# A change to a kernel

A Trainium2 kernel in Tile. Each change is traced through the code before it is run; then its result is given, and at the end why.

## The inputs

From the reference program:

~~~python
kernel_name = 'mk_adj_resnorm_d2_adj_256_fabafa'
def setup_inputs(seed: int = 0):
    np.random.seed(seed)
    _w = jnp.asarray
    def _rec_inputs():
        import jax
        import jax.numpy as jnp
        _gk = jax.random.key(seed)
        x = -0.0002928 + 1 * jax.random.normal(jax.random.fold_in(_gk, 1), (16, 1024, 256), jnp.float32)
        _a = jax.random.bernoulli(jax.random.fold_in(_gk, 2), 0.03125, (1024, 1024))
        _a = jnp.logical_or(_a, jnp.swapaxes(_a, -1, -2))
        _a = jnp.logical_or(_a, jnp.eye(1024, dtype=bool))
        _af = _a.astype(jnp.float32)
        _af = _af * jax.random.uniform(jax.random.fold_in(_gk, 3), (1024, 1024), jnp.float32, 0.05, 5.06092)
        adj = _af
        return x, adj
    x, adj = _rec_inputs()
    def _L0_gnn_setup():
        import jax, jax.numpy as jnp
        import numpy as np
        HEADS = 4
        key = jax.random.key(seed)
        k1, k2, k3 = jax.random.split(key, 3)
        B, N, C = (16, 1024, 256)
        x = jax.random.normal(k1, (B, N, C), dtype=jnp.float32)
        para = jnp.ones((1, C, 32, 32), dtype=jnp.float32)
        adj = jax.random.normal(k2, (N, N), dtype=jnp.float32)
        kv_w = jax.random.normal(k3, (C, 2 * C), dtype=jnp.float32) * 0.02
        return {'x': x, 'para': para, 'adj': adj, 'kv_w': kv_w}
    _L0_gnn_all = _L0_gnn_setup()
    _L0_gnn_in = {k: v for k, v in _L0_gnn_all.items() if k in ('para', 'kv_w', )}
    del _L0_gnn_all
    def _L1_gnn_setup():
        import jax, jax.numpy as jnp
        import numpy as np
        EPS = 1e-05
        def _batchnorm(x, gamma, beta):
            mu = jnp.mean(x, axis=0)
            var = jnp.var(x, axis=0)
            return (x - mu) * jax.lax.rsqrt(var + EPS) * gamma + beta
        key = jax.random.key(seed)
        ks = jax.random.split(key, 4)
        b, n, d, h, o = (32, 2048, 256, 512, 256)
        features = jax.random.normal(ks[0], (b, n, d), dtype=jnp.float32)
        A = jax.random.uniform(ks[1], (n, n), dtype=jnp.float32)
        lim1 = float(np.sqrt(6.0 / (d + h)))
        W1 = jax.random.uniform(ks[2], (h, d), minval=-lim1, maxval=lim1, dtype=jnp.float32)
        b1 = jnp.zeros((h,), jnp.float32)
        lim2 = float(np.sqrt(6.0 / (h + o)))
        W2 = jax.random.uniform(ks[3], (o, h), minval=-lim2, maxval=lim2, dtype=jnp.float32)
        b2 = jnp.zeros((o,), jnp.float32)
        g1 = jnp.ones((h,), jnp.float32)
        be1 = jnp.zeros((h,), jnp.float32)
        g2 = jnp.ones((o,), jnp.float32)
        be2 = jnp.zeros((o,), jnp.float32)
        return {'features': features, 'A': A, 'W1': W1, 'b1': b1, 'g1': g1, 'be1': be1, 'W2': W2, 'b2': b2, 'g2': g2, 'be2': be2}
    _L1_gnn_all = _L1_gnn_setup()
    _L1_gnn_in = {k: v for k, v in _L1_gnn_all.items() if k in ('W1', 'b1', 'g1', 'be1', 'W2', 'b2', 'g2', 'be2', )}
    del _L1_gnn_all
    return {
        "x": x,
        "adj": adj,
        "L0_gnn_para": _L0_gnn_in["para"],
        "L0_gnn_kv_w": _L0_gnn_in["kv_w"],
        "L1_gnn_W1": _L1_gnn_in["W1"],
        "L1_gnn_b1": _L1_gnn_in["b1"],
        "L1_gnn_g1": _L1_gnn_in["g1"],
        "L1_gnn_be1": _L1_gnn_in["be1"],
        "L1_gnn_W2": _L1_gnn_in["W2"],
        "L1_gnn_b2": _L1_gnn_in["b2"],
        "L1_gnn_g2": _L1_gnn_in["g2"],
        "L1_gnn_be2": _L1_gnn_in["be2"],
    }
~~~

## The kernel

This version passes the check below. Parts that the changes do not touch are left out, as marked.

~~~python
import itertools
from contextlib import ExitStack
import numpy as np
import concourse.bass as bass
import concourse.tile as tile
from concourse import mybir
from concourse.masks import make_identity
from concourse._compat import with_exitstack
F32 = mybir.dt.float32
I32 = mybir.dt.int32
AF = mybir.ActivationFunctionType
ALU = mybir.AluOpType
# ... lines 13 to 15 left out
P = 128
HALF = 512
# ... lines 18 to 36 left out
):
    nc = tc.nc
    B, N, C = x.shape
    H = 4
    D = C // H
    NCH = N // P
    CC = C // P
# ... lines 44 to 49 left out
    ps_s = ctx.enter_context(tc.tile_pool(name="g_ps_s", bufs=2, space=PSUM))
# ... lines 51 to 53 left out
        return ps_s.tile([P, N], F32, tag="s", name=name)
    def tile_t(name):
        return ps_t.tile([P, HALF], F32, tag="t", name=name)
# ... lines 57 to 75 left out
        st = small.tile([P, NCH, 6], F32, tag="ln_st", name=f"st_{name}")
# ... lines 77 to 96 left out
    graph = ExitStack()
    adj_pool = graph.enter_context(tc.tile_pool(name="g_adj", bufs=1))
    adj_s = adj_pool.tile([P, NCH, N], F32, name="adj_s")
    with (
        tc.tile_pool(name="g_l0c", bufs=1) as l0c,
        tc.tile_pool(name="g_xp", bufs=3) as xp,
        tc.tile_pool(name="g_xTp", bufs=2) as xTp,
        tc.tile_pool(name="g_crp", bufs=1) as crp,
        tc.tile_pool(name="g_wgp", bufs=NCH) as wgp,
        tc.tile_pool(name="g_qkv", bufs=2) as qkv,
        tc.tile_pool(name="g_pp", bufs=3) as pp,
        tc.tile_pool(name="g_ptp", bufs=3) as ptp,
    ):
        para_s = l0c.tile([P, CC, N], F32, name="para_s")
        kvw_s = l0c.tile([P, CC, 2 * C], F32, name="kvw_s")
        st = {}
# ... lines 113 to 118 left out
        nc.sync.dma_start(kvw_s, kv_w.rearrange("(c p) k -> p c k", p=P))
        nc.sync.dma_start(para_s, para.rearrange("o (c p) i j -> p (o c) (i j)", p=P))
        load_columns()
        def prologue(b):
            s = st[b]
            xt = s["x"]
            steps = []
            def step(f, *a):
                steps.append((f, a))
            def begin():
                s["xT"] = xTp.tile([P, CC, N], F32, tag="xT", name=f"xT_{b}")
# ... lines 130 to 133 left out
            def transpose_x(c, half):
                pt = tile_t(f"pxT_{b}_{c}_{half}")
                for j in range(4):
                    nc.tensor.transpose(
                        pt[:, j * P : (j + 1) * P], xt[:, 4 * half + j, c * P : (c + 1) * P], ident
                    )
                nc.vector.tensor_copy(s["xT"][:, c, half * HALF : (half + 1) * HALF], pt)
            def row_means():
                ps = tile_s(f"pcr_{b}")
                for half in range(2):
                    hs = slice(half * HALF, (half + 1) * HALF)
                    for c in range(CC):
                        nc.tensor.matmul(
                            ps[:, hs], mean_w, s["xT"][:, c, hs], start=(c == 0), stop=(c == CC - 1)
                        )
                s["crow"] = crp.tile([P, N], F32, tag="crow", name=f"crow_{b}")
                nc.scalar.copy(s["crow"], ps)
            def weights(n):
                w = wgp.tile([P, N], F32, tag="wg", name=f"wg_{b}_{n}")
# ... lines 153 to 158 left out
            def graph_mm(c, part):
                if part == 0:
                    s["pg"] = tile_s(f"pg_{b}_{c}")
                    if c == 0:
                        s["qT"] = qkv.tile([P, CC, N], F32, tag="qT", name=f"qT_{b}")
                ps = s["pg"]
                for n in range(4 * part, 4 * part + 4):
                    for half in range(2):
                        hs = slice(half * HALF, (half + 1) * HALF)
# ... lines 168 to 171 left out
                if part == 1:
                    q = s["qT"][:, c, :]
# ... lines 174 to 177 left out
            def keys(kc):
                if kc == 0:
                    s["kT"] = qkv.tile([P, CC, N], F32, tag="kT", name=f"kT_{b}")
                ps = tile_s(f"pk_{b}_{kc}")
                for c in range(CC):
                    for half in range(2):
                        hs = slice(half * HALF, (half + 1) * HALF)
                        nc.tensor.matmul(
                            ps[:, hs], kvw_s[:, c, kc * P : (kc + 1) * P], s["xT"][:, c, hs],
                            start=(c == 0), stop=(c == CC - 1),
                        )
                nc.scalar.copy(s["kT"][:, kc, :], ps)
            def values(pair):
                if pair == 0:
                    s["v"] = qkv.tile([P, NCH, C], F32, tag="v", name=f"v_{b}")
                pt = tile_t(f"pv_{b}_{pair}")
                for j in range(2):
                    n = 2 * pair + j
                    for c in range(CC):
                        nc.tensor.matmul(
                            pt[:, j * C : (j + 1) * C], s["xT"][:, c, n * P : (n + 1) * P],
                            kvw_s[:, c, C : 2 * C], start=(c == 0), stop=(c == CC - 1),
                        )
                nc.vector.tensor_copy(
                    s["v"][:, 2 * pair : 2 * pair + 2, :].rearrange("p n c -> p (n c)"), pt
                )
            step(begin)
            for c in range(CC):
                for half in range(2):
                    step(transpose_x, c, half)
            step(row_means)
            for n in range(NCH):
                step(weights, n)
                if n % 2:
                    step(values, n // 2)
            for kc in range(CC):
                step(keys, kc)
            for c in range(CC):
                for part in range(2):
                    step(graph_mm, c, part)
            return steps
        units = [(b, h, n) for b in range(B) for h in range(H) for n in range(NCH)]
        A = {}
        def scores(i):
            b, h, n = units[i]
            r = slice((h % 2) * D, (h % 2) * D + D)
            qT, kT = st[b]["qT"], st[b]["kT"]
            ps = tile_s(f"ps_{i}")
            for half in range(2):
                hs = slice(half * HALF, (half + 1) * HALF)
                nc.tensor.matmul(
                    ps[:, hs], qT[r, h // 2, n * P : (n + 1) * P], kT[r, h // 2, hs],
# ... lines 230 to 239 left out
        def transpose_p(i):
            p = A[i]["p"]
            pT = ptp.tile([P, NCH, P], F32, tag="pT", name=f"pT_{i}")
            for half in range(2):
                pt = tile_t(f"ppT_{i}_{half}")
                for j in range(4):
                    m = 4 * half + j
                    nc.tensor.transpose(
                        pt[:, j * P : (j + 1) * P], p[:, m * P : (m + 1) * P], ident
                    )
                dst = pT[:, 4 * half : 4 * half + 4, :].rearrange("p a b -> p (a b)")
                if half == 0:
                    nc.vector.tensor_copy(dst, pt)
                else:
                    nc.scalar.copy(dst, pt)
            A[i]["pT"] = pT
        def outputs(i):
# ... lines 257 to 259 left out
            hs = slice(h * D, (h + 1) * D)
# ... lines 261 to 294 left out
    def transpose_weights(src, dst, rows, colsn, pool):
        t = pool.tile([P, rows // P, colsn], F32, name=f"wl_{rows}")
        nc.sync.dma_start(t, src.rearrange("(r p) c -> p r c", p=P))
        for c in range(colsn // P):
            pt = tile_t(f"pw_{rows}_{c}")
            for r in range(rows // P):
                nc.tensor.transpose(pt[:, r * P : (r + 1) * P], t[:, r, c * P : (c + 1) * P], ident)
            nc.vector.tensor_copy(dst[:, c, :], pt[:, :rows])
    bn1_st = const.tile([P, HC, 2 * B, 6], F32, name="bn1_st")
    bn2_st = const.tile([P, CC, 2 * B, 6], F32, name="bn2_st")
    with (
        tc.tile_pool(name="g_wl", bufs=1) as wl,
        tc.tile_pool(name="g_ah", bufs=1) as ah,
        tc.tile_pool(name="g_x1p", bufs=3) as x1p,
        tc.tile_pool(name="g_aggp", bufs=2) as aggp,
        tc.tile_pool(name="g_hp", bufs=2) as hp,
    ):
# ... lines 312 to 338 left out
        for m in range(NCH):
            for half in range(2):
                pt = tile_t(f"pah_{m}_{half}")
                for j in range(4):
                    nc.tensor.transpose(
                        pt[:, j * P : (j + 1) * P], adj_s[:, 4 * half + j, m * P : (m + 1) * P], ident
                    )
                nc.vector.tensor_scalar(
                    ahT[:, m, half * HALF : (half + 1) * HALF], pt, dinv[:, m : m + 1], None, ALU.mult
                )
        agg = {}
        def aggregate(b):
# ... lines 351 to 353 left out
            for c in range(CC):
                ps = tile_s(f"pagg_{b}_{c}")
                for m in range(NCH):
                    for half in range(2):
                        hs = slice(half * HALF, (half + 1) * HALF)
# ... lines 359 to 364 left out
        def linear1(b):
            t = agg.pop(b)
            ht = hp.tile([P, HC, N], F32, tag="h", name=f"hw_{b}")
            for k in range(HC):
                ps = tile_s(f"ph_{b}_{k}")
                for c in range(CC):
                    for half in range(2):
                        hs = slice(half * HALF, (half + 1) * HALF)
# ... lines 373 to 377 left out
                for half in range(2):
                    nc.vector.bn_stats(
                        bn1_st[:, k, 2 * b + half, :], ht[:, k, half * HALF : (half + 1) * HALF]
# ... lines 381 to 387 left out
    graph.close()
# ... lines 389 to 396 left out
    with tc.tile_pool(name="g_o2p", bufs=1) as o2p:
# ... lines 398 to 400 left out
        with tc.tile_pool(name="g_hl", bufs=3) as hl:
            mv1, sg1 = batchnorm_coeffs(bn1_st, cols["g1"], HC, "bn1")
            for b in range(B):
# ... lines 404 to 413 left out
                for c in range(CC):
                    ps = tile_s(f"po2_{b}_{c}")
                    for k in range(HC):
                        for half in range(2):
                            hs = slice(half * HALF, (half + 1) * HALF)
# ... lines 419 to 425 left out
                    for half in range(2):
                        nc.vector.bn_stats(
                            bn2_st[:, c, 2 * b + half, :],
                            o2T[b][:, c, half * HALF : (half + 1) * HALF],
                        )
        with tc.tile_pool(name="g_fin", bufs=4) as fin:
            mv2, sg2 = batchnorm_coeffs(bn2_st, cols["g2"], CC, "bn2")
            for b in range(B):
# ... lines 434 to 441 left out
                for pair in range(NCH // 2):
                    pt = tile_t(f"pf_{b}_{pair}")
                    for j in range(2):
                        n = 2 * pair + j
                        for c in range(CC):
                            nc.tensor.transpose(
                                pt[:, j * C + c * P : j * C + (c + 1) * P],
                                o2T[b][:, c, n * P : (n + 1) * P], ident,
                            )
                    xs = xt[:, 2 * pair : 2 * pair + 2, :].rearrange("p n c -> p (n c)")
                    nc.vector.tensor_add(xs, pt, xs)
# ... lines 453 to 472 left out
):
    nc = tc.nc
    B, N, C = x.shape
    H = 4
    D = C // H
    NCH = N // P
    CC = C // P
# ... lines 480 to 495 left out
    def tile_t(name):
        return psum["t"].tile([P, HALF], F32, tag="t", name=name)
    def tile_o(name):
        return psum["o"].tile([P, HALF], F32, tag="o", name=name)
# ... lines 500 to 504 left out
    den_d = [dram.tile([H, HALF], F32, tag=f"den_{g}", name=f"den_{g}") for g in range(2 * B)]
# ... lines 506 to 508 left out
    o_d = [
        dram.tile([NQ, SQ, HALF // SQ, SQ], F32, tag=f"o_{g}", name=f"o_{g}")
# ... lines 511 to 525 left out
        st = small.tile([P, NCH, 6], F32, tag="ln_st", name=f"st_{name}")
# ... lines 527 to 537 left out
        st = small.tile([P, NCH, 6], F32, tag="ln_st", name=f"st_{name}")
# ... lines 539 to 557 left out
    def products(name, bank, out, mm, temps, bias):
# ... lines 559 to 565 left out
        def p1():
            t["a"] = bank(f"a_{name}")
            mm(1, t["a"], True)
            t["p1"] = temps("p1", name)
            nc.scalar.copy(t["p1"], t["a"])
        def p6():
# ... lines 572 to 574 left out
            add(t["u2"], t["b"], t["p1"], up)
        def p2():
            mm(2, t["a"], False)
            if up is None:
                nc.scalar.copy(out[0], t["a"])
            else:
                nc.scalar.activation(out[0], t["a"], AF.Identity, bias=up)
        def p7():
            mm(7, t["b"], False)
            t["u3"] = temps("u3", name)
            add(t["u3"], t["b"], t["p1"], low)
        def p5():
# ... lines 587 to 589 left out
        def p4():
            mm(4, t["b"], False)
            add(out[2], t["b"], t["p1"], low)
        def p3():
            mm(3, t["c"], False)
            nc.vector.tensor_add(out[1], t["c"], t["u2"])
        return [p1, p6, p2, p7, p5, p4, p3]
# ... lines 597 to 606 left out
    H0, H1 = slice(0, HALF), slice(HALF, N)
    C0, C1 = slice(0, P), slice(P, C)
    M0, M1 = slice(0, NCH // 2), slice(NCH // 2, NCH)
# ... lines 610 to 619 left out
    graph = ExitStack()
    crp = graph.enter_context(tc.tile_pool(name="crp", bufs=1))
    wgp = graph.enter_context(tc.tile_pool(name="wgp", bufs=NCH))
    adjp = graph.enter_context(tc.tile_pool(name="adjp", bufs=1))
    xTp = graph.enter_context(tc.tile_pool(name="xTp", bufs=1))
# ... lines 625 to 627 left out
    with (
        tc.tile_pool(name="l0c", bufs=1) as l0c,
        tc.tile_pool(name="qkv", bufs=2) as qkv,
        tc.tile_pool(name="pp", bufs=4) as pp,
        tc.tile_pool(name="accp", bufs=2) as accp,
        tc.tile_pool(name="op", bufs=2) as op,
        tc.tile_pool(name="osp", bufs=1) as osp,
        tc.tile_pool(name="xsp", bufs=1) as xsp,
    ):
        adj_s = adjp.tile([P, NCH, N], F32, tag="adj", name="adj_s")
        para_s = pap.tile([P, CC, N], F32, tag="pa", name="para_s")
        kvw_s = l0c.tile([P, CC, 2 * C], F32, name="kvw_s")
        kvS = l0c.tile([P, 3, 2, P], F32, name="kvS")
        kvA = [
            [kvw_s[:, c, :].rearrange("p (t k q) -> p t k q", t=2, k=CC)[:, :, kc, :] for c in range(CC)]
            for kc in range(CC)
        ]
        def kv_weight_sums():
            (a11, a12), (a21, a22) = kvA
            s2, s3, s4 = (kvS[:, i] for i in range(3))
            nc.gpsimd.tensor_tensor(s3, a11, a21, ALU.subtract)
            nc.gpsimd.tensor_tensor(a21, a21, a22, ALU.add)
            nc.gpsimd.tensor_tensor(s2, a21, a11, ALU.subtract)
            nc.gpsimd.tensor_tensor(s4, a12, s2, ALU.subtract)
        st = {}
# ... lines 653 to 661 left out
        def load_squares(b, c):
            xs = st[b]["xS", c] = xsp.tile([P, N // SQ, SQ], F32, tag="xS", name=f"xS_{b}_{c}")
# ... lines 664 to 667 left out
        nc.sync.dma_start(kvw_s, kv_w.rearrange("(c p) k -> p c k", p=P))
# ... lines 669 to 682 left out
        def prologue(b):
            s = st[b]
            xt = s["x"]
            first, steps, side = [], [], []
            def step(f, *a):
                steps.append((f, a))
# ... lines 689 to 698 left out
            def transpose_x(c, half):
                if c == 0 and half == 0:
                    s["xT"] = xTp.tile([P, CC, N], F32, tag="xT", name=f"xT_{b}")
                pt = tile_t(f"pxT_{b}_{c}_{half}")
                for j in range(4):
                    nc.tensor.transpose(
                        pt[:, j * P : (j + 1) * P], xt[:, 4 * half + j, c * P : (c + 1) * P], ident
                    )
                nc.scalar.copy(s["xT"][:, c, half * HALF : (half + 1) * HALF], pt)
            def transpose_squares(c):
                if c == 0:
                    s["xT"] = xTp.tile([P, CC, N], F32, tag="xT", name=f"xT_{b}")
                nc.vector.transpose(
                    s["xT"][:, c, :], s["xS", c].rearrange("p j i -> p (j i)")
                )
            def weights_abs(n):
                w = wgp.tile([P, N], F32, tag="wg", name=f"wg_{b}_{n}")
# ... lines 716 to 732 left out
            def left_first():
# ... lines 734 to 742 left out
            def right(k):
# ... lines 744 to 751 left out
            def product(k, ps, start):
                S = s["S"]
                for i in KC:
                    left, right = {
                        1: (xt[:, i, C0], lo(i, H0)),
                        2: (xt[:, i + NCH // 2, C0], hi(i, H0)),
                        3: (S[:, 1, i], hi(i, H1)),
                        4: (xt[:, i + NCH // 2, C1], hi(i, H0)),
                        5: (S[:, 0, i], lo(i, H1)),
                        6: (S[:, 0, i], hi(i, H1)),
                        7: (S[:, 1, i], lo(i, H0)),
                    }[k]
                    nc.tensor.matmul(
                        ps, left, right, start=(start and i == 0), stop=(i == NCH // 2 - 1),
                        skip_group_check=True,
                    )
            def q_at(c, hs):
                return s["qT"][:, c, hs]
# ... lines 770 to 776 left out
            def p1():
                q_tile()
                pg["a"] = tile_t(f"pga_{b}")
                product(1, pg["a"], True)
                nc.scalar.copy(q_at(1, H0), pg["a"])
            def p3():
                pg["d"] = tile_t(f"pgd_{b}")
                product(3, pg["d"], True)
                nc.scalar.copy(q_at(0, H1), pg["d"])
            def p2():
                product(2, pg["a"], False)
                nc.vector.tensor_mul(q_at(0, H0), pg["a"], para_s[:, 0, H0])
                rectify(0, H0)
            def between(u):
                if u < 7:
                    right(u - 3)
                if u == 6:
                    nc.vector.tensor_add(q_at(0, H1), q_at(0, H1), q_at(1, H0))
                if u == 7:
                    left_third()
            def p6():
                pg["b"] = tile_t(f"pgb_{b}")
                product(6, pg["b"], True)
                nc.vector.tensor_add(q_at(0, H1), pg["b"], q_at(0, H1))
                left_last()
            def p7():
                product(7, pg["b"], False)
                nc.vector.tensor_add(q_at(1, H1), pg["b"], q_at(1, H0))
            def p5():
                pg["c"] = tile_t(f"pgc_{b}")
                product(5, pg["c"], True)
                for c in range(CC):
                    nc.vector.tensor_add(q_at(c, H1), pg["c"], q_at(c, H1))
                for c in range(CC):
                    weigh(c, H1)
            def p4():
                product(4, pg["b"], False)
                nc.vector.tensor_add(q_at(1, H0), pg["b"], q_at(1, H0))
                weigh(1, H0)
            def queries(c, hs, ps):
                q = s["qT"][:, c, hs]
                nc.vector.scalar_tensor_tensor(
                    q, ps, -scale, para_s[:, c, hs], op0=ALU.mult, op1=ALU.mult
                )
                nc.scalar.activation(q, q, AF.Relu)
            def graph_first(n):
# ... lines 823 to 829 stand in the diff
                            s["pg"][2 * c + half], xt[:, n, c * P : (c + 1) * P], s["wg", n][:, hs],
                            start=(n == 0), stop=(n == NCH - 1),
                        )
                if n == NCH - 1:
# ... lines 834 to 863 stand in the diff
                return s["qT"]
            kv = {}
            def kv_tiles():
                s["kT"] = qkv.tile([P, CC, N], F32, tag="kT", name=f"kT_{b}")
                s["v"] = qkv.tile([P, NCH, C], F32, tag="v", name=f"v_{b}")
                xT, T2 = s["xT"], q_tile()[:, 1, H1]
                kv["right"] = {
                    1: xT[:, 0, H0], 2: xT[:, 1, H0], 3: xT[:, 1, H1], 4: xT[:, 0, H1],
                    5: xT[:, 0, H1], 6: T2, 7: xT[:, 0, H0],
                }
                kv["left"] = {
                    1: kvA[0][0], 2: kvA[0][1], 3: kvS[:, 2], 4: kvA[1][1],
                    5: kvA[1][0], 6: kvS[:, 0], 7: kvS[:, 1],
                }
                for t in range(2):
                    for r in range(CC):
                        for half, hs in enumerate((H0, H1)):
                            kv["out", t, r, half] = (
                                s["v"][:, 4 * half : 4 * half + 4, r * P : (r + 1) * P] if t
                                else s["kT"][:, r, hs]
                            )
            def kv_sum(k):
                x11, x12, x21, x22 = (s["xT"][:, c, hs] for c in range(CC) for hs in (H0, H1))
                dst, one, two = {
                    1: (x12, x12, x11),
                    2: (q_tile()[:, 1, H1], x22, x12),
                    3: (x11, q_tile()[:, 1, H1], x11),
                    4: (x12, x21, q_tile()[:, 1, H1]),
                }[k]
                nc.vector.tensor_tensor(dst, one, two, ALU.subtract)
            def kv_mm(k, t, ps, start):
                left, right = kv["left"][k][:, t, :], kv["right"][k]
                if t == 0:
                    nc.tensor.matmul(ps, left, right, start=start, stop=True, skip_group_check=True)
                    return
                for n in range(4):
                    nc.tensor.matmul(
                        ps[:, n * P : (n + 1) * P], right[:, n * P : (n + 1) * P], left,
                        start=(start and n == 0), stop=(n == 3), skip_group_check=True,
                    )
            def kv_add(t, ps, dst, one):
                if t:
                    ps = ps.rearrange("p (n q) -> p n q", n=4)
                dst, one = kv["out", t, *dst], kv["out", t, *one]
                nc.vector.tensor_tensor(dst, ps, one, ALU.add)
            def kv_step(k, t):
                up0, up1, low0, low1 = (0, 0), (0, 1), (1, 0), (1, 1)
                if k == 1:
                    ps = tile_t(f"kva_{b}_{t}")
                    kv_mm(1, t, ps, True)
                    src = ps.rearrange("p (n q) -> p n q", n=4) if t else ps
                    nc.scalar.copy(kv["out", t, 0, 0], src)
                elif k == 6:
                    ps = tile_o(f"kvb_{b}_{t}")
                    kv_mm(6, t, ps, True)
                    kv_add(t, ps, low0, up0)
                elif k == 5:
                    ps = kv["c", t] = tile_s(f"kvc_{b}_{t}")[:, H0]
                    kv_mm(5, t, ps, True)
                    kv_add(t, ps, low1, low0)
                elif k == 7:
                    kv["d", t] = tile_t(f"kvd_{b}_{t}")
                    kv_mm(7, t, kv["d", t], True)
                    kv_add(t, kv["d", t], low1, low1)
                elif k == 3:
                    ps = kv["c", t]
                    kv_mm(3, t, ps, False)
                    kv_add(t, ps, up1, low0)
                elif k == 4:
                    kv_mm(4, t, kv["d", t], False)
                    kv_add(t, kv["d", t], low0, low0)
            def kv_last():
                ps = tile_s(f"kve_{b}")
                for t in range(2):
                    kv_mm(2, t, ps[:, (H0, H1)[t]], True)
                return [(kv_add, (t, ps[:, (H0, H1)[t]], (0, 0), (0, 0))) for t in range(2)]
            if b == 0:
                for i in range(2 * CC):
                    first.append((transpose_x, (i % 2, i // 2)))
                first.append((begin, ()))
# ... lines 944 to 952 stand in the diff
                for n in range(NCH):
                    side.append((weights_abs, (n,)))
                    side.append((weights_tanh, (n,)))
                    if n:
                        side.append((weights_adj, (n - 1,)))
                side.append((weights_adj, (NCH - 1,)))
            else:
                a, t, j = weights_abs, weights_tanh, weights_adj
                side += [(f, (n,)) for f, n in (
                    (a, 0), (t, 0), (a, 1), (j, 0), (t, 1), (a, 2), (t, 2), (a, 3),
# ... lines 963 to 973 stand in the diff
            (b, pr, qh, m) for b in range(B) for pr in range(PAIRS) for qh in range(2)
            for m in range(NCH)
        ]
        PER = PAIRS * 2 * NCH
        A = {}
        G = {}
        def scores(i):
            b, pr, qh, m = units[i]
            qT, kT = st[b]["qT"], st[b]["kT"]
            ps = tile_s(f"ps_{i}")
            for kh in range(2):
                for hd in range(2):
                    r = slice(hd * D, (hd + 1) * D)
                    ks = slice(m * P + kh * D, m * P + (kh + 1) * D)
                    nc.tensor.matmul(
                        ps[kh * D : (kh + 1) * D, hd * HALF : (hd + 1) * HALF], kT[r, pr, ks],
                        qT[r, pr, qh * HALF : (qh + 1) * HALF], start=True, stop=True,
                    )
            p = pp.tile([P, N], F32, tag="p", name=f"p_{i}")
            nc.scalar.activation(p, ps, AF.Exp)
            A[i] = p
        def outputs(i):
            b, pr, qh, m = units[i]
            s, p = st[b], A.pop(i)
            if m == 0:
                G[b, pr, qh] = {
                    "po": [tile_o(f"po_{i}_{kh}") for kh in range(2)],
                    "acc": accp.tile([P, N], F32, tag="acc", name=f"acc_{i}"),
                }
            g = G[b, pr, qh]
            for hd in range(2):
                h = 2 * pr + hd
                for kh in range(2):
                    r = slice(kh * D, (kh + 1) * D)
                    nc.tensor.matmul(
                        g["po"][kh][hd * D : (hd + 1) * D, :], s["v"][r, m, h * D : (h + 1) * D],
                        p[r, hd * HALF : (hd + 1) * HALF], start=(m == 0), stop=(m == NCH - 1),
# ... lines 1011 to 1020 left out
            if m == NCH - 1:
                k = (b * PAIRS + pr) * 2 + qh
                g["oT"] = op.tile([P, HALF], F32, tag="oT", name=f"oT_{k}")
                nc.scalar.copy(g["oT"], g["po"][0])
# ... lines 1025 to 1031 left out
        def squares(b, pr, qh):
            k = (b * PAIRS + pr) * 2 + qh
            oS = osp.tile([P, HALF], F32, tag="oS", name=f"oS_{k}")
# ... lines 1035 to 1044 left out
        def normalise(b, pr):
            k = b * PAIRS + pr
            last = k == B * PAIRS - 1
            den = tile_s("den_last")[:, H0] if last else tile_t(f"den_{k}")
            for i in range(4):
                nc.tensor.matmul(
                    den[i * 32 : (i + 1) * 32, :], ones[:, :32],
                    G[b, pr, i // 2]["acc"][:, (i % 2) * HALF : (i % 2 + 1) * HALF],
# ... lines 1053 to 1055 left out
            row = pool.tile([P, HALF], F32, tag=tag, name=f"drow_{k}")
            nc.scalar.copy(row, den)
            for i in range(4):
                nc.sync.dma_start(den_d[k][i : i + 1, :], row[i * 32 : i * 32 + 1, :])
            for qh in range(2):
                col = small.tile([P, 4, 2], F32, tag="dcol", name=f"dcol_{k}_{qh}")
# ... lines 1062 to 1067 left out
        def residual(b, pr, qh):
# ... lines 1069 to 1073 left out
            if pr == PAIRS - 1 and b < B - 2:
                o = g["o"].rearrange("p n q d -> p n (q d)")
                for n in range(4):
                    for h in range(2):
                        hs = slice(h * D, (h + 1) * D)
# ... lines 1079 to 1089 left out
            pt = tile_s(f"poT_{k}")[:, H0]
            for j in range(4):
                nc.tensor.transpose(
                    pt[:, j * P : (j + 1) * P], g["oT"][:, j * P : (j + 1) * P], ident
                )
            o = op.tile([P, 4, 2, D], F32, tag="o", name=f"o_{k}")
            nc.vector.tensor_mul(
                o, pt.rearrange("p (n h d) -> p n h d", h=2, d=D), r
# ... lines 1098 to 1103 left out
        def moments_x1(b, power, ns):
            s = st[b]
            xt, junk = s["x"], st[b + 2]["graph"]["q_tile"]()[:, 1, HALF + C :]
# ... lines 1107 to 1119 left out
            ns = slice(ns[0], ns[-1] + 1)
# ... lines 1121 to 1139 left out
        def run(fs, k):
            for f, a in fs[:k]:
                f(*a)
            del fs[:k]
# ... lines 1144 to 1148 left out
        def load_weights():
            t = xTp.tile([P, CC, N], F32, tag="xT", name="wl")
# ... lines 1151 to 1154 left out
        def transpose_weights(part):
            if part == 0:
# ... lines 1157 to 1159 left out
                for c in range(CC):
                    pt = tile_t(f"pw1_{c}")
                    for r in range(HC):
                        nc.tensor.transpose(
                            pt[:, r * P : (r + 1) * P], wl["w1"][:, r, c * P : (c + 1) * P], ident
                        )
                    nc.scalar.copy(wl["w1T"][:, c, :], pt)
                return
            for pair in range(HC // 2):
                pt = tile_t(f"pw2_{pair}")
                for j in range(2):
                    k = 2 * pair + j
                    for r in range(CC):
                        nc.tensor.transpose(
                            pt[:, j * C + r * P : j * C + (r + 1) * P],
                            wl["w2"][:, r, k * P : (k + 1) * P], ident,
                        )
                nc.scalar.copy(
                    wl["w2T"][:, 2 * pair : 2 * pair + 2, :].rearrange("p k c -> p (k c)"), pt
# ... lines 1179 to 1219 left out
        def adjacency_sums(i):
            if i == 0:
                aht["T"] = adjp.tile([P, 4, NCH // 2, HALF], F32, tag="adj", name="aT")
# ... lines 1223 to 1227 left out
        x1l = {}
        def load_x1l(b):
            x1l[b] = xp.tile([P, NCH, C], F32, tag="x", name=f"x1l_{b}")
            nc.sync.dma_start(x1l[b], x1_chunks[b])
        agg = {}
        def aggregate_first(m):
            if m == 0:
                agg[0] = xTp.tile([P, CC, N], F32, tag="xT", name="agg_0")
                agg["ps"] = [[tile(f"pagg_{i}") for i in range(2)] for tile in (tile_o, tile_t)]
            for c in (1, 0):
                for half, hs in enumerate((H0, H1)):
                    nc.tensor.matmul(
                        agg["ps"][c][half], x1l[0][:, m, c * P : (c + 1) * P], aht[m][:, hs],
                        start=(m == 0), stop=(m == NCH - 1),
                    )
            if m == NCH - 1:
                for c in (1, 0):
                    for half, hs in enumerate((H0, H1)):
                        nc.scalar.copy(agg[0][:, c, hs], agg["ps"][c][half])
        BURST = 2
        bursts = [range(i, i + BURST) for i in range(0, len(units), BURST)]
        PERB = PER // BURST
        with tc.manual_schedule(
            engines={
                mybir.EngineType.PE, mybir.EngineType.Activation, mybir.EngineType.DVE,
                mybir.EngineType.SP,
            }
        ):
            first, steps, side = prologue(0)
# ... lines 1257 to 1271 stand in the diff
                if n in (1, 5):
                    run(next_first, 1)
                if n == 5:
                    total(1)
                    total(2)
                if n == 1:
                    load_squares(1, 1)
                if n:
                    run(next_side, 3)
            tiles()
            for k in (1, 6, 5, 7, 3, 4):
                product(k, 0)
                product(k, 1)
                if k == 1:
                    total(3)
                elif k == 5:
                    total(4)
                run(next_side, 1 if k == 1 else 0)
            run(next_side, 99)
            full, sums, late = [], [], []
            rows_of = []
            def back(j):
                for i in bursts[j]:
                    outputs(i)
                b, pr, qh, m = units[bursts[j][-1]]
                if m == NCH - 1 and qh == 1:
                    sums.append((normalise, (b, pr)))
                    for q in range(2):
                        full.append((residual, (b, pr, q)))
# ... lines 1301 to 1330 left out
            for j in range(len(bursts)):
# ... lines 1332 to 1337 left out
                if u == 0:
                    steps, side = next_steps, next_side
# ... lines 1340 to 1361 left out
                elif u == 0:
                    if b == 0:
                        run(rows_of, 1)
                        run(side, 99)
                    else:
                        tiles, total, product, kv_last = st[b + 1]["graph"]["kv"]
                        tiles()
                        total(2)
                        for i, k in enumerate((1, 6, 5, 7, 3, 4)):
                            if i == 0:
                                run(side, 1)
                            product(k, 0)
                            product(k, 1)
                            if i == 0:
                                run(rows_of, 1)
                                run(side, 1)
                                total(3)
                            run(side, (1, 2, 2, 2, 1, 0)[i])
                            if i == 2:
                                total(4)
                elif u < 4:
                    if u == 1:
                        run(full, 2)
                    run(side, (None, 1, 2, 3)[u])
                    if u == 3:
                        st[b + 1]["graph"]["left_first"]()
                    if u > 1:
                        run(late, 1)
                elif u == 4:
                    gr = st[b + 1]["graph"]
                    p, kv_last = gr["p"], gr["kv"][3]
                    run(late, 1)
                    p[1]()
                    run(kv_last(), 2)
                    gr["right"](1)
# ... lines 1397 to 1399 left out
                elif u == 8:
                    gr = st[b + 1]["graph"]
# ... lines 1402 to 1410 left out
                    gr["right"](4)
                    p[5]()
                    p[4]()
                elif u < 8:
                    st[b + 1]["graph"]["between"](u)
                else:
# ... lines 1417 to 1427 left out
                    if u == 14 and b + 2 < B:
                        st[b + 2]["graph"]["kv"][1](1)
# ... lines 1430 to 1473 left out
    with (
        tc.tile_pool(name="ps4", bufs=4, space=PSUM) as ps4,
        tc.tile_pool(name="strt", bufs=1) as strt,
        tc.tile_pool(name="strs", bufs=2) as strs,
        tc.tile_pool(name="aggp", bufs=1) as aggp,
        tc.tile_pool(name="hp", bufs=2) as hp,
    ):
        banks = itertools.cycle(["s"] * 4 + ["t"] * 2 + ["o"] * 2)
        def bank(name):
            kind = next(banks)
            if kind == "s":
                return ps4.tile([P, HALF], F32, tag="bank", name=name)
            return {"t": tile_t, "o": tile_o}[kind](name)
        def temps(k):
            return lambda key, name: strt.tile([P, HALF], F32, tag=f"{key}{k}", name=f"{key}_{name}")
        bn1_st = strt.tile([P, HC, 2 * B, 6], F32, name="bn1_st")
        wS = strt.tile([P, 4, C], F32, name="wS")
        F0, F1 = slice(0, C), slice(C, FH)
# ... lines 1492 to 1499 left out
        def aggregate(b):
            pool, tag = (aggp, "agg") if b % 2 else (xTp, "xT")
            t = agg[b] = pool.tile([P, CC, N], F32, tag=tag, name=f"agg_{b}")
            xt, S, aT = x1l[b], x1S[b], aht["T"]
            def mm(k, ps, start):
                for i in range(NCH // 2):
                    lo, hi = aht[i], aht[i + NCH // 2]
                    left, right = {
# ... lines 1508 to 1515 left out
                    nc.tensor.matmul(
                        ps, left, right, start=(start and i == 0), stop=(i == NCH // 2 - 1),
# ... lines 1518 to 1521 left out
        def linear1(b):
            t = agg.pop(b)
            ht = hp.tile([P, HC, N], F32, tag="h", name=f"hw_{b}")
            tT = strs.tile([P, 4, HALF], F32, tag="tT", name=f"tT_{b}")
# ... lines 1526 to 1529 left out
            steps = []
            for g in range(2):
                up, low = g, 2 + g
                def mm(k, ps, start, g=g):
                    f0 = slice(g * P, (g + 1) * P)
                    f1 = slice(C + g * P, C + (g + 1) * P)
                    left, right = {
# ... lines 1537 to 1544 left out
                    nc.tensor.matmul(ps, left, right, start=start, stop=True, skip_group_check=True)
                places = ((up, H0, 0), (up, H1, 1), (low, H0, 0), (low, H1, 1))
                out = [ht[:, k, hs] for k, hs, _ in places]
                bias = (cols["b1"][:, up : up + 1], cols["b1"][:, low : low + 1])
                steps += products(f"h{b}_{g}", bank, out, mm, temps("h"), bias)
                def stats(places=places, out=out):
                    for (k, _, half), o in zip(places, out):
                        nc.vector.bn_stats(bn1_st[:, k, 2 * b + half, :], o)
                steps.append(stats)
            steps.append(lambda: nc.gpsimd.dma_start(h_d[b], ht))
            return steps
# ... lines 1556 to 1569 left out
        def run_linear(steps, k):
            while steps and k:
                name = steps[0].__name__
                steps.pop(0)()
                k -= name.startswith("p")
            while steps and not steps[0].__name__.startswith("p"):
                steps.pop(0)()
# ... lines 1577 to 1583 left out
        for b in range(1, B):
# ... lines 1585 to 1593 left out
            steps = aggregate(b)
            for i, step in enumerate(steps):
                step()
                if b > 1 or i > 0:
                    run_linear(lin, counts[b > 1][i])
                if i == len(steps) - 1 and b < B - 1:
# ... lines 1600 to 1617 left out
        for k in range(HC):
            ps = [bank(f"ph_{k}_{half}") for half in range(2)]
# ... lines 1620 to 1636 left out
    graph.close()
    part_psum = open_psum()
    with tc.tile_pool(name="hl", bufs=4) as hl, tc.tile_pool(name="o2p", bufs=1) as o2p:
# ... lines 1640 to 1651 left out
        def load_h(b):
            parts[b] = [hl.tile([P, 2, N], F32, tag="hl", name=f"hl_{b}_{i}") for i in range(2)]
# ... lines 1654 to 1658 left out
        K0, K1 = slice(0, HC // 2), slice(HC // 2, HC)
# ... lines 1660 to 1663 left out
        def second_sum(b, i):
            return o2T[B - 1][:, b % 2, i * HALF : (i + 1) * HALF]
# ... lines 1666 to 1675 left out
        def linear2_seven(b):
            X = parts[b]
            hs_of.pop(b)
            def mm(k, ps, start):
                for i in range(2):
                    left, right = {
# ... lines 1682 to 1689 left out
                    nc.tensor.matmul(
                        ps, left, right, start=(start and i == 0), stop=(i == 1),
                        skip_group_check=True,
                    )
            def bank(name):
                if name[0] == "c":
                    return tile_s(name)[:, H0]
                return {"a": tile_o, "b": tile_t}[name[0]](name)
            def temps(key, name):
                return out[{"p1": 2, "u2": 1, "u3": 3}[key]]
# ... lines 1700 to 1702 left out
        def statistics2(b, i):
            c, half = i // 2, i % 2
            nc.vector.bn_stats(
                bn2_st[:, c, 2 * b + half, :], o2T[b][:, c, half * HALF : (half + 1) * HALF]
# ... lines 1707 to 1711 left out
        for b in range(B):
            if b + 2 < B and b not in SEVEN:
                load_h(b + 2)
            if b in SEVEN:
# ... lines 1716 to 1718 left out
                p1, p6, p2, p7, p5, p4, p3 = linear2_seven(b)
                p1()
# ... lines 1721 to 1723 left out
                p6()
                run(rest, 1)
                p2()
# ... lines 1727 to 1730 left out
                p7()
# ... lines 1732 to 1737 left out
                p5()
                run(ahead, 1)
                p4()
                run(ahead, 2)
                p3()
# ... lines 1743 to 1752 left out
            pss = [tile_s(f"po2_{b}_{c}") for c in range(CC if b < B - 1 else CC - 1)]
# ... lines 1754 to 1797 left out
        with (
            tc.tile_pool(name="ps_held", bufs=2, space=PSUM) as ps_held,
            tc.tile_pool(name="ps_sum", bufs=2, space=PSUM) as ps_sum,
        ):
# ... lines 1802 to 1805 left out
            def held_bank(name):
                kind = next(places)
                if kind == "h":
                    return ps_held.tile([P, HALF], F32, tag="held", name=name)
                return {"t": tile_t, "o": tile_o}[kind](name)
            def back(b, pair, ps, cs=range(CC)):
                for c in cs:
                    for j in range(2):
                        nc.tensor.matmul(
                            ps[:, j * C + c * P : j * C + (c + 1) * P],
                            o2T[b][:, c, 2 * pair + j :: NCH], ident,
                            start=(j == c == 0), stop=(pair < 2), is_transpose=True,
                            skip_group_check=True,
                        )
                if pair > 1 and CC - 1 in cs:
                    nc.tensor.matmul(
                        ps, ident, xf[b][:, 2 * pair : 2 * pair + 2, :].rearrange("p n c -> p (n c)"),
                        start=False, stop=True, skip_group_check=True,
                    )
            def residual2(b):
# ... lines 1826 to 1828 left out
                pts = [ps_sum.tile([P, HALF], F32, tag="sum", name=f"pf_{b}_{pair}") for pair in range(2)]
                held[b] = [
                    held_bank(f"held_{b}_{i}") for i in range(2)
                ]
                pts += held[b]
                if b == 0:
                    for pair in range(4):
                        back(b, pair, pts[pair], (0,))
                for pair in range(2):
                    pt = pts[pair]
                    back(b, pair, pt, range(CC) if b else (1,))
                    xs = xt[:, 2 * pair : 2 * pair + 2, :].rearrange("p n c -> p (n c)")
                    nc.vector.tensor_add(xs, pt, xs)
                    for n in (2 * pair, 2 * pair + 1):
# ... lines 1843 to 1845 left out
                for pair in range(2, 4):
                    back(b, pair, pts[pair], range(CC) if b else (1,))
                    for j in range(2):
                        nc.vector.bn_stats(st[:, 2 * pair + j, :], pts[pair][:, j * C : (j + 1) * C])
# ... lines 1850 to 1852 left out
                return (coefficients(b, st, slice(0, NCH), pool),) * 2
            def coefficients(b, st, ns, pool):
                me, qe, mo, qo = (st[:, ns, k] for k in (1, 2, 4, 5))
                w = small.tile([P, 4, NCH], F32, tag="ln_w", name=f"w_l1_{b}_{ns.start}")
# ... lines 1857 to 1923 left out
def kernel_body(tc: tile.TileContext, *args):
    with tc.tile_pool(name="flag", bufs=1, space=DRAM) as flag:
# ... lines 1926 to 1954 left out
~~~

## The check

Each version is built for the chip and then run in the instruction-level simulator with its race detector on. The run must end, and the outputs must be finite and agree with the reference within bounds. A version can fail by a data race, a semaphore race, a deadlock, NaN or inf, wrong values, a read of memory that it has not written, or a refusal by the build. The simulator fills memory that was never written with NaN and refuses most reads of bytes that still belong to an earlier tile. Tile gives a tile its slot at its first write; tiles of one tag take their slots in the order in which the code first writes them, while other ready work may be reordered; a deadlock over slots is found when the kernel is built.

## Change 1, to the kernel above

~~~diff
--- before.py
+++ after.py
@@ -823,7 +823,7 @@
                 if n == 0:
                     both = tile_s("pg_0_0")
                     s["pg"] = [both[:, H0], both[:, H1], tile_o("pg_0_1_0"), tile_o("pg_0_1_1")]
-                    s["qT"] = qkv.tile([P, CC, N], F32, tag="qT", name="qT_0")
+                    q_tile()
                 for c in range(CC):
                     for half, hs in enumerate((H0, H1)):
                         nc.tensor.matmul(
@@ -834,30 +834,6 @@
                     for c in range(CC):
                         for half, hs in enumerate((H0, H1)):
                             queries(c, hs, s["pg"][2 * c + half])
-            def keys(kc, half):
-                if kc == 0 and half == 0:
-                    s["kT"] = qkv.tile([P, CC, N], F32, tag="kT", name=f"kT_{b}")
-                ps = tile_t(f"pk_{b}_{kc}_{half}")
-                hs = slice(half * HALF, (half + 1) * HALF)
-                for c in range(CC):
-                    nc.tensor.matmul(
-                        ps, kvw_s[:, c, kc * P : (kc + 1) * P], s["xT"][:, c, hs],
-                        start=(c == 0), stop=(c == CC - 1),
-                    )
-                nc.scalar.copy(s["kT"][:, kc, hs], ps)
-            def values(pair):
-                if pair == 0:
-                    s["v"] = qkv.tile([P, NCH, C], F32, tag="v", name=f"v_{b}")
-                pt = tile_t(f"pv_{b}_{pair}")
-                for j in range(2):
-                    n = 2 * pair + j
-                    for c in range(CC):
-                        nc.tensor.matmul(
-                            pt[:, j * C : (j + 1) * C], s["xT"][:, c, n * P : (n + 1) * P],
-                            kvw_s[:, c, C : 2 * C], start=(c == 0), stop=(c == CC - 1),
-                        )
-                copy = nc.scalar.copy if pair % 2 and b else nc.vector.tensor_copy
-                copy(s["v"][:, 2 * pair : 2 * pair + 2, :].rearrange("p n c -> p (n c)"), pt)
             def q_tile():
                 if "qT" not in s:
                     s["qT"] = qkv.tile([P, CC, N], F32, tag="qT", name=f"qT_{b}")
@@ -944,9 +920,6 @@
             else:
                 first.append((begin, ()))
                 first += [(transpose_squares, (c,)) for c in range(CC)]
-            for i in range(0 if b else 4):
-                step(values, i)
-                step(keys, i // 2, i % 2)
             for n in range(NCH if b == 0 else 0):
                 step(graph_first, n)
             if b < 2:
@@ -963,11 +936,10 @@
                     (t, 3), (j, 1), (a, 4), (t, 4), (a, 5), (t, 5), (a, 6), (t, 6), (a, 7), (t, 7),
                     (j, 2), (j, 3), (j, 4), (j, 5), (j, 6), (j, 7),
                 )]
-            if b:
-                s["graph"] = dict(
-                    between=between, p=(None, p1, p2, p3, p4, p5, p6, p7), right=right, left_first=left_first,
-                    kv=(kv_tiles, kv_sum, kv_step, kv_last), q_tile=q_tile,
-                )
+            s["graph"] = dict(
+                between=between, p=(None, p1, p2, p3, p4, p5, p6, p7), right=right, left_first=left_first,
+                kv=(kv_tiles, kv_sum, kv_step, kv_last), q_tile=q_tile,
+            )
             return first, steps, side
         PAIRS = H // 2
         units = [
@@ -1257,15 +1229,26 @@
             run(first, 5)
             load_rest()
             next_first, next_steps, next_side = prologue(1)
-            for i in range(8):
-                run(steps, 1)
-                if i > 3:
-                    run(side, 2)
-                if i == 6:
+            kv_weight_sums()
+            tiles, total, product, kv_last = st[0]["graph"]["kv"]
+            tiles()
+            total(1)
+            total(2)
+            product(1, 0)
+            product(1, 1)
+            total(3)
+            second = kv_last()
+            for k in (6, 5, 7, 3, 4):
+                product(k, 0)
+                product(k, 1)
+                run(second, 2)
+                if k == 5:
+                    total(4)
+                run(side, 2)
+                if k == 3:
                     run(next_first, 1)
                     load_squares(1, 0)
             run(side, 99)
-            kv_weight_sums()
             tiles, total, product, kv_last = st[1]["graph"]["kv"]
             for n in range(NCH):
                 run(steps, 1)
~~~

### Trace

1. The hunks, in order.
   - Hunk 1: `graph_first(0)` calls `q_tile()` instead of allocating `qT_0` itself (tag `qT`).
   - Hunk 2: `keys` and `values` are removed. They used `tile_t` banks, raw `kvw_s`, `kT` and `v`.
   - Hunk 3: the eight `values`/`keys` steps of batch 0 go, so `steps` of batch 0 now begins with `graph_first`.
   - Hunk 4: `s["graph"]` is set for every batch.
   - Hunk 5: `kv_weight_sums()` comes earlier. Batch 0 runs the seven-product scheme (`xT_0`, `qT_0`, `kvS`, tags s, t and o), with product 2 early and its adds in `second`. `side` and the start of batch 1 are interleaved.

2. Hunk 1: can `qT_0` be allocated twice? `q_tile` tests `if "qT" not in s` and otherwise returns the stored tile. The first caller is now `tiles()`, through `T2 = q_tile()[:, 1, H1]`. The first write is `total(2)`, into `[:, 1, H1]`. `graph_first(0)` then finds the key, and `queries` writes all four quarters at n = 7. Tag `qT` has two slots, and `qT_1` is first written by batch 1's `total(2)` at n = 5, so it now comes after `qT_0`.

3. Hunks 2 and 3: are any steps lost or left over? Batch 0's old list had 8 key/value steps and then 8 `graph_first` steps. The first 8 were consumed by the removed `for i in range(8)` loop. The remaining 8 meet `for n in range(NCH): run(steps, 1)` one per trip, as before. Batches above 0 had `range(0 if b else 4)`, which was empty for them.

4. Hunk 4: all the names in the dict (`between`, `p1` to `p7`, `right`, `left_first` and the kv functions) are defined in every `prologue` call. The other printed users read `st[1]` or index `b + 1` or `b + 2`; `st[0]["graph"]` is read only in hunk 5.

5. Weight sums. `kv_weight_sums` overwrites `a21` with `a21 + a22`, which would have spoiled raw `keys` and `values`. Both are gone, and batch 0 now expects the sums. `kvw_s` is loaded by the earlier `nc.sync.dma_start(kvw_s, ...)`, a tile dependency for GpSimd. `kvS` slots 1, 0 and 2 are each written before PE reads them. The operands are SBUF only, which GpSimd can reach.

6. Is `xT_0` complete and free to be overwritten in place? `run(first, 5)` runs the transposes (0,0), (1,0), (0,1), (1,1) and then `begin`, which covers both channels and both halves. The later printed consumer `graph_first` reads `xt` and `wg`, not `xT`.
   - `total(1)`: x12 becomes x12−x11.
   - `total(2)`: T2 = x22−x12+x11.
   - Products 1 read the original x11.
   - `total(3)`: x11 becomes x22−x12.
   - Product 2 reads `xT[:, 1, H0]` (x21), which nothing changes, and `kvA[0][1]` (a12), also unchanged.
   - Product 6 reads T2; product 5 reads the x12 slot before `total(4)` turns it into x21−T2.
   - Product 7 reads the x11 slot, product 3 reads x22, product 4 reads the new x12 slot.
   
   Each operand holds the intended value.

7. Does the early addition of product 2 spoil anything that still needs M1? `kv["out", t, 0, 0]` holds M1 after product 1. Its sole reader is k = 6: `kv_add(t, ps, low0, up0)`, for both t, giving U2 = M6+M1. `run(second, 2)` comes after both, in the first trip, and makes up0 = M1+M2. After that:
   - k = 5: low1 = M5+U2.
   - k = 7: low1 = U2+M5+M7.
   - k = 3: up1 = M5+M3+U2.
   - k = 4: low0 = U2+M7+M4.
   
   None reads up0. `run` deletes what it ran, so later `run(second, 2)` calls find an empty list. All four quarters of `kT` and `v` are written before scores.

8. PSUM slots. The line opening the pools is left out, but the later cycle of four "s", two "t" and two "o" banks fits two double-bank s tiles, two t and two o.
   - Tag s: `kve_0` is the first, `kvc_0_0` the second, and `kvc_0_1` needs the slot of `kve_0`. The last reads of `kve_0` are the `second` adds at k = 6, ahead of k = 5. Both `kvc` tiles end at k = 3, before `pg_0_0`.
   - Tag t: `kva_0_0` and `kva_0_1` end in ACT copies; `kvd_0_0` and `kvd_0_1` are held from k = 7 to k = 4.
   - Tag o: the `kvb` tiles end at k = 6, before `pg_0_1_*`.
   
   Printed code has no cycle.

9. Accumulation bits. `kve_0` takes t = 0 in its H0 bank and t = 1 in its H1 bank; for t = 1 only n = 0 starts. The Trainium skill's PSUM page says a starting matmul clears the bank's bits over its quadrants and that later ones overwrite where a bit is clear, so columns 128 to 511 are overwritten. Products 3 and 4 run without start on columns whose bits products 5 and 7 set, so they add. The DVE adds take one PSUM and one SBUF input, which is within that page's limit of one PSUM tensor input. Same-bank accesses of two engines stay within one tile, where Tile orders them.

10. Do the interleaved side steps fit? Batch 0's `side` has 24 entries. The old loop had run 6 of them when it started `begin` of batch 1; the new loop has run 8 by that point (two at each of k = 6, 5, 7, 3). A single-slot buffer such as `crow` is therefore no worse off. `run(side, 99)` still precedes `graph_first`, so all `wg` tiles exist.

11. What does `begin` of batch 1 meet at k = 3? Both t banks are held by `kvd` until product 4, while s and o are free. Should `begin` take a t bank, PE would stall in its fixed order. Its body is left out, so this stays open and cannot carry the verdict. The side steps at k = 7 and 3 share this exposure; their bodies are also left out.

12. Start of batch 1. `next_first` holds three entries: `begin` at k = 3 and the square transposes at n = 1 and n = 5, as before. `xT_1` shares a one-slot pool with `xT_0`. Its first write is at n = 1, after product 4, the last reader of `xT_0`. `load_squares(1, 0)` fills the single `xS` slot, and `load_squares(1, 1)` follows the first transpose. Order preserved.

13. Weighing. No printed line gives a race, a stale read or a wrong sum. The riskiest new access is the early addition of product 2 into the quarter holding M1. It is closed by `run(second, 2)` standing after `product(6, 0)` and `product(6, 1)`, which also frees `kve_0` before `kvc_0_1`. The remaining doubt is a hidden t bank in `begin` or the side steps, which would be a deadlock. The forecast is that the version passes.

Verdict before the run: it passes the check (chance of passing: 82 in 100).

### Result

The version passed the check.

## Why change 1 passed

A near version deadlocked:

~~~text
DeadlockException: Deadlock detected!
Tile kvc_0_1_380 (needed by I-381, InstMatmult from kernel.py::876) is waiting for a slot of tag 's' of pool 'ps_s' (bufs=2); all of that tag's slots are held by kvc_0_0_377, kve_0_358.
If the tiles on a line above must be live at the same time, raise bufs= for their tag or give some of them another tag.
  line 1934, in kernel: with _tile.TileContext(nc) as tc:
~~~

From that version to this one:

~~~diff
--- before.py
+++ after.py
@@ -1242,5 +1242,5 @@
                 product(k, 0)
                 product(k, 1)
-                run(second, 1)
+                run(second, 2)
                 if k == 5:
                     total(4)
~~~

The change could most easily have broken over tag `s`, which has two slots per the message (`bufs=2`). Three tiles are wanted in turn: `kve_0` from `kv_last()`, then `kvc_0_0` and `kvc_0_1` from `product(5, 0)` and `product(5, 1)`. `kvc_0_0` stays live until its `k == 3` add, so `kvc_0_1` can only take the slot of `kve_0`. That slot comes free when both adds returned by `kv_last` have read it.

`run(second, 2)` issues both adds in the k = 6 trip, before k = 5. It cannot come earlier: `kv_add(t, ps, low0, up0)` for both t must read M1 in `kv["out", t, 0, 0]` before those adds change it to M1 + M2.

With `run(second, 1)`, the t = 1 add came only after `product(5, 1)`. PE's matmul into `kvc_0_1` waited for `kve_0`, and the add that would release it stood later in DVE's order, behind the k = 5 add for t = 1, which reads `kvc_0_1`. The message agrees: `kvc_0_1_380` waits, with slots held by `kvc_0_0_377, kve_0_358`. The message states that a tile waits for a slot of its tag while other tiles hold all of them; the order of the adds comes from the code under `tc.manual_schedule`.

On a chip. No chip run of this version is shown, and a pass in the simulator leaves that open.

The trace in hindsight. Step 8 decided it: it names `kve_0`, `kvc_0_0` and `kvc_0_1` in slot order and puts the release at k = 6; step 7 shows that M1 has been read by then. Recounted: 24 side entries for batch 0 (8 + 8 + 7 + 1), 6 run before `begin` in the old loop and 8 in the new, three entries in `next_first`; all hold. Step 8 rested its bank counts on a later cycle because the pool lines are left out; the message confirms two for `s`. Step 11 left open whether `begin` or the side steps need a `t` bank; the pass settles that no deadlock follows in this order, without showing their bodies.

When a loop interleaves deferred reads of a PSUM tile with new tiles of the same two-slot tag under a fixed schedule, and the second tile stays live past the third tile's first write, check that every deferred read of the oldest tile is issued before the third tile's first write.
